# A change to a kernel

A Trainium2 kernel in raw Bass. Each change is traced through the code before it is run; then its result is given, and at the end why.

## The inputs

From the reference program:

~~~python
kernel_name = 'mk_gps_d2_gnn_r8_f0ffe3'
~~~

The reference program's inputs, by name, type and shape:

~~~text
x: float32 [3125, 512]
src: int32 [53125]
dst: int32 [53125]
edge_attr_32: float32 [53125, 32]
edge_attr_4: float32 [53125, 4]
L0_gnn_Wk: float32 [512, 512]
L0_gnn_bk: float32 [512]
L0_gnn_Wq: float32 [512, 512]
L0_gnn_bq: float32 [512]
L0_gnn_Wv: float32 [512, 512]
L0_gnn_bv: float32 [512]
L0_gnn_Wff: float32 [512, 512]
L0_gnn_bff: float32 [512]
L0_mix_qkv_w: float32 [1536, 512]
L0_mix_qkv_b: float32 [1536]
L0_mix_out_w: float32 [512, 512]
L0_mix_out_b: float32 [512]
L0_mix_ln_gamma: float32 [512]
L0_mix_ln_beta: float32 [512]
L0_ffn_Wg: float32 [512, 8]
L0_ffn_bg: float32 [8]
L0_ffn_W1: float32 [8, 512, 256]
L0_ffn_b1: float32 [8, 256]
L0_ffn_W2: float32 [8, 256, 512]
L0_ffn_b2: float32 [8, 512]
L1_gnn_W_pre0: float32 [128, 128]
L1_gnn_b_pre0: float32 [128]
L1_gnn_W_pre1: float32 [128, 128]
L1_gnn_W_nd0: float32 [128, 128]
L1_gnn_b_nd0: float32 [128]
L1_gnn_W_nd1: float32 [128, 128]
L1_gnn_W_g1: float32 [256, 256]
L1_gnn_b_g1: float32 [256]
L1_gnn_W_g2: float32 [256, 256]
L1_gnn_b_g2: float32 [256]
L1_gnn_W_f1: float32 [32, 32]
L1_gnn_W_f2: float32 [32, 512]
L1_gnn_W_s1: float32 [384, 32]
L1_gnn_W_s2: float32 [32, 512]
L1_gnn_W_o0: float32 [128, 128]
L1_gnn_b_o0: float32 [128]
L1_gnn_W_o1: float32 [128, 128]
L1_mix_W_qkv: float32 [1536, 512]
L1_mix_W_proj: float32 [512, 512]
L1_mix_b_proj: float32 [512]
L1_ffn_Wg: float32 [512, 16]
L1_ffn_bg: float32 [16]
L1_ffn_We: float32 [16, 512, 512]
L1_ffn_be: float32 [16, 512]
~~~

## The kernel

This version passes the check below. Parts that the changes do not touch are left out, as marked.

~~~python
from contextlib import ExitStack
import concourse.bass as bass
from concourse import mybir
F32 = mybir.dt.float32
I32 = mybir.dt.int32
BF16 = mybir.dt.bfloat16
F16 = mybir.dt.float16
ALU = mybir.AluOpType
ACT = mybir.ActivationFunctionType
AX = mybir.AxisListType.X
RMAX = bass.bass_isa.ReduceOp.max
P = 128
N = 3125
D = 512
NT = -(-N // P)
NP = NT * P
E = 53125
EU = 16
ET = -(-E // (P * EU)) * EU
# ... lines 20 to 27 left out
SPARE = NP
ACCR = NP + P
NACC = 2
QF = 256
NX0 = 8
NX1 = 16
XS = (2 * NP + NX0 * (P - 1)) // P
XO = -(-XS // 4) * 4
HID = 32
STATS = 7
ST = (ET * P + NT * (P - 1)) // P
# ... lines 39 to 47 left out
def need(eng, sem, value):
    if isinstance(value, int) and value <= 0:
        return
    eng.wait_ge(sem, value)
# ... lines 52 to 61 left out
class Stage:
# ... lines 63 to 72 left out
    def sb(self, name, shape, dt=F32):
        return self.ctx.enter_context(self.nc.sbuf_tensor(f"{self.name}_{name}", shape, dt))
    def ps(self, name, shape, dt=F32):
        return self.ctx.enter_context(self.nc.psum_tensor(f"{self.name}_{name}", shape, dt))
# ... lines 77 to 84 left out
    def did(self, ins):
        self.k += 1
        ins.then_inc(self.sem, 1)
    def wait(self):
        self.eng.wait_ge(self.sem, self.base + self.k)
    def end(self):
        assert self.k == self.per_pass, (self.k, self.per_pass)
def norm_factors(vec, s_step, at, keep, tmp, eps=1e-5):
# ... lines 93 to 103 left out
def lead_rows(vec, s_t, node, count, spare, go, ints):
    vec.tensor_scalar(go[:, 0, :], count[:], 1.0, None, ALU.min).then_inc(s_t, 1)
    vec.tensor_scalar(go[:, 1, :], node[:], -1.0, spare[:], ALU.mult, ALU.add).then_inc(s_t, 1)
# ... lines 107 to 118 left out
def load_consts(nc, io, keep):
    with Stage(nc, "consts") as s:
        ints = s.sb("ints", [P, 2, ET], I32)
        digits, lines = s.sb("digits", [P, 2, ET], I32), s.sb("lines", [P, 2, ET], BF16)
# ... lines 123 to 172 left out
def sort_keys(vec, s_k, s_key, s_cnt, sort, keep):
# ... lines 174 to 176 left out
    def member():
# ... lines 178 to 183 left out
        vec.scalar_tensor_tensor(sort.rec[:, :, 1], sort.group[:], -float(P), sort.key[:], ALU.mult, ALU.add)
        vec.tensor_tensor(sort.member[:], sort.group[:].unsqueeze(1).broadcast_to(wide), over_edges(sort.groups[:]),
                          ALU.is_equal).then_inc(s_k, 1)
# ... lines 187 to 210 left out
    def place(c):
        cols = slice(SORT_W * c, SORT_W * (c + 1))
        at = 14 + 3 * c
# ... lines 214 to 219 left out
        vec.tensor_reduce(sort.pos[:, cols], sort.work[:].rearrange("p g t -> p t g"), AX, ALU.add).then_inc(s_k, 1)
    def rows():
        at = 14 + 3 * SORT_C
        vec.wait_ge(s_k, at)
        vec.tensor_copy(sort.hi[:], sort.pos[:]).then_inc(s_k, 1)
# ... lines 225 to 228 left out
        vec.tensor_scalar(sort.pos[:], sort.lane[:], float(ST), None, ALU.mult).then_inc(s_k, 1)
        vec.wait_ge(s_k, at + 4)
        vec.scalar_tensor_tensor(sort.row[:], sort.hi[:], 1.0 / P, sort.pos[:], ALU.mult, ALU.add).then_inc(s_k, 1)
    def owners():
        at = 14 + 3 * SORT_C + 5
# ... lines 234 to 244 left out
def front0(nc, io, keep):
    with Stage(nc, "f0") as s:
# ... lines 247 to 257 left out
        sort.row = s.sb("row", [P, ET], I32)
# ... lines 259 to 261 left out
        row_now, rec_now = s.sb("row_now", [P, 2, EH], I32), s.sb("rec_now", [P, 2, EH, 2], I32)
        sort.padded = s.sb("padded", [P, NT], I32)
# ... lines 264 to 273 left out
        s_bias, s_up = s.sem("table_biases"), s.sem("sort_constants")
# ... lines 275 to 282 left out
        s_mix, s_y, s_e, s_el, s_v, s_kv, s_q, s_end = (s.sem(n) for n in (
# ... lines 284 to 286 left out
        with nc.Block() as block:
            @block.sync
            def _(sp):
# ... lines 290 to 302 left out
                def tables(i):
                    for j in range(U):
# ... lines 305 to 307 left out
                        for w in range(3):
                            sp.wait_ge(s_rows, 3 * n + w + 1)
                            sp.dma_start(io["att_rows"][w][bass.ds(n * P, P), :], rows[:, w, :]).then_inc(s_store[w], 16)
# ... lines 311 to 323 left out
                def lines(b):
                    for h in range(2):
                        need(sp, s_bc, 4 * (b - 1) + 2 * (h + 1))
                        sp.dma_start(line[:, h, :], slines[:, bass.ds((2 * b + h) * EH * P, EH * P)]).then_inc(s_line[h], 16)
# ... lines 328 to 352 left out
            def _(pool):
                pool.dma_start(upper[:], io["upper"][:, :]).then_inc(s_up, 16)
                pool.dma_start(sort.tiles[:], io["tiles"][0:1, :]).then_inc(s_up, 16)
                pool.wait_ge(s_empty, 16)
                pool.wait_ge(s_k, SORTED)
                def body(b):
                    for h in range(2):
                        need(pool, s_put[h], 16 * EH * b)
                        pool.tensor_copy(row_now[:, h, :], sort.row[:, bass.ds(EU * b + EH * h, EH)])
                        pool.tensor_copy(rec_now[:, h, :, :], sort.rec[:, bass.ds(EU * b + EH * h, EH), :]).then_inc(s_now, 1)
                        pool.wait_ge(s_now, 2 * b + h + 1)
                        for k in range(EH):
                            pool.sem_inc(s_go, 1)
                            pool.indirect_dma_start(
                                io["slots"], bass.IndirectOffsetOnAxis(ap=row_now[:, h, k:k + 1], axis=0), rec_now[:, h, k, :], None,
# ... lines 368 to 370 left out
            def _(vec):
# ... lines 372 to 376 left out
                def norms(n):
                    need(vec, s_tp, 2 * n)
                    need(vec, s_res, n)
                    vec.tensor_scalar(xn[:], keep.X[:, n, :], keep.mean[:, bass.ds(n, 1)],
                                      keep.rstd[:, bass.ds(n, 1)], ALU.subtract, ALU.mult).then_inc(s_xn, 1)
                    vec.wait_ge(s_xn, n + 1)
                    vec.tensor_scalar(xh[:], xn[:], keep.rstd2[:, bass.ds(n, 1)], None, ALU.mult).then_inc(s_xh, 1)
# ... lines 384 to 419 left out
                def count(b, k):
# ... lines 421 to 424 left out
                    vec.scalar_tensor_tensor(junk[:], pd[k // 4 % 2][:, P * (k % 4):P * (k % 4 + 1)],
                                             keep.src[:, bass.ds(t, 1)], lower[:], ALU.is_equal, ALU.mult,
                                             accum_out=keep.count[:, bass.ds(t, 1)]).then_inc(s_cnt, 1)
                def mix_sums(b):
# ... lines 429 to 431 left out
                    vec.tensor_tensor(y[:, 0, :].rearrange("p (c n) -> p c n", c=KC),
                                      acc[0][:].rearrange("p (c n) -> p c n", c=KC),
                                      bq[:].unsqueeze(2).broadcast_to([P, KC, P]), ALU.add).then_inc(s_y, 1)
                    vec.wait_ge(s_mix, 3 * b + 2)
                    vec.tensor_tensor(y[:, 1, :], acc[1][:], bkv[:, 0, :], ALU.add).then_inc(s_y, 1)
# ... lines 437 to 474 left out
            def _(act):
# ... lines 476 to 493 left out
                def mix(b):
                    for k in range(2):
                        act.wait_ge(s_y, 2 * b + k + 1)
# ... lines 497 to 507 left out
            def _(pe):
# ... lines 509 to 524 left out
                def group_counts():
                    pe.wait_ge(s_up, 32)
# ... lines 527 to 554 left out
                def queries(b, k, i):
# ... lines 556 to 558 left out
                    need(pe, s_y, 2 * (b - 1) + 1)
# ... lines 560 to 582 left out
                def mix(i, k):
# ... lines 584 to 590 left out
                    if not last_pass(b):
                        row_product(b, k, 1, s_y, 2 * b)
# ... lines 593 to 607 left out
def owned(nc, engine, keep, b):
    regs = []
    for j in range(SQ):
        _, four = nc.values_load_multi_w_load_instructions(
            keep.owner[0:1, bass.ds(SB * b + 4 * j, 4)], engines=[engine], min_val=0, max_val=NT - 1,
# ... lines 613 to 615 left out
def scores0(nc, io, keep):
    with Stage(nc, "s0") as s:
        ix = s.sb("ix", [P, SB], I32)
# ... lines 619 to 631 left out
        with nc.Block() as block:
            @block.sync
            def _(sp):
                sp.dma_start(neg[:], io["neg"][:, :]).then_inc(s_neg, 16)
                lines = io["loc_l"].rearrange("(q a) p -> q (a p)", a=4)
                def body(b):
                    for j in range(SQ):
                        need(sp, s_bc, SQ * (b - 1) + j + 1)
                        sp.dma_start(line[:, j, :], lines[bass.ds(SQ * b + j, 1), :]).then_inc(s_line[j], 16)
                passes(sp, SN, body)
            @block.gpsimd
            def _(pool):
                def body(b):
                    for k in range(SB):
# ... lines 646 to 650 left out
                        pool.indirect_dma_start(
                            krow[:, k % SS, :], None, io["att_rows"][1],
                            bass.IndirectOffsetOnAxis(ap=ix[:, k:k + 1], axis=0),
# ... lines 654 to 656 left out
            def _(vec):
# ... lines 658 to 663 left out
                def score(t, k):
                    vec.wait_ge(s_prod, t + 1)
                    vec.tensor_reduce(keep.att[:, bass.ds(t, 1), :].rearrange("p t h -> p (t h)"),
# ... lines 667 to 676 left out
            def _(act):
                act.wait_ge(s_neg, 16)
                def indices(b, h):
                    need(act, s_att, SB * (b - 1) + SS * (h + 1))
                    act.activation(ix[:, SS * h:SS * (h + 1)], keep.slot[:, bass.ds(SB * b + SS * h, SS), 0], ACT.Copy).then_inc(s_ix[h], 1)
# ... lines 682 to 724 left out
def weights0(nc, io, keep):
    with Stage(nc, "w0") as s:
# ... lines 727 to 730 left out
        with nc.Block() as block:
# ... lines 732 to 740 left out
            def _(vec):
                vec.tensor_scalar(empty[:], keep.loc[:], float(P), -1e30, ALU.is_ge, ALU.mult).then_inc(s_t, 1)
# ... lines 743 to 749 left out
def messages0(nc, io, keep):
    with Stage(nc, "m0") as s:
        ix = s.sb("ix", [P, SB], I32)
        vrow = s.sb("vrow", [P, SS, D])
        numbers = s.sb("numbers", [P, P])
# ... lines 755 to 761 left out
        with nc.Block() as block:
            @block.sync
            def _(sp):
                sp.dma_start(numbers[:], io["numbers"][:, :]).then_inc(s_num, 16)
            @block.gpsimd
            def _(pool):
                def body(b):
                    for k in range(SB):
# ... lines 770 to 774 left out
                        pool.indirect_dma_start(
                            vrow[:, k % SS, :], None, io["att_rows"][2],
                            bass.IndirectOffsetOnAxis(ap=ix[:, k:k + 1], axis=0),
# ... lines 778 to 780 left out
            def _(vec):
                vec.memset(keep.acc[:], 0.0).then_inc(s_clear, 1)
                vec.wait_ge(s_clear, 1)
                def message(b, k):
# ... lines 785 to 787 left out
                    weights = keep.att[:, bass.ds(t, 1), :].rearrange("p t h -> p (t h)")
# ... lines 789 to 803 left out
            def _(act):
                act.wait_ge(s_num, 16)
                def indices(b, h):
                    need(act, s_mm, SB * (b - 1) + SS * (h + 1))
                    act.activation(ix[:, SS * h:SS * (h + 1)], keep.slot[:, bass.ds(SB * b + SS * h, SS), 0], ACT.Copy).then_inc(s_ix[h], 1)
                def equals(b, j):
                    q = SQ * b + j
                    need(act, s_same, q if j == 0 else q - 1)
                    for a in range(4):
                        ins = act.activation(away[:, j % 2, a, :], numbers[:], ACT.Abs, bias=keep.loc[:, bass.ds(4 * q + a, 1)])
# ... lines 814 to 827 left out
            def _(pe):
                def body(b):
                    for k in range(SB):
# ... lines 831 to 835 left out
                        mine = same[:, k // 4, k % 4, :]
                        pe.matmul(pm[k % 4][:, 0:D], mine, vrow[:, k % SS, :], start=True, stop=True)
                        pe.matmul(pm[k % 4][:, D:ACCW], mine, keep.att[:, bass.ds(t, 1), :].rearrange("p t h -> p (t h)"),
                                  start=True, stop=True).then_inc(s_mm, 1)
                passes(pe, SN, body)
def leads1(nc, io, keep):
    with Stage(nc, "w1") as s:
        spare = s.sb("spare", [P, 1])
        go = s.sb("go", [P, 2, ET])
        ints = s.sb("ints", [P, ET], I32)
        s_in, s_t, s_out = s.sem("spare"), s.sem("steps"), s.sem("out")
        with nc.Block() as block:
            @block.sync
            def _(sp):
                sp.dma_start(spare[:], io["spare"][:, :]).then_inc(s_in, 16)
                sp.wait_ge(s_t, LEAD_STEPS)
                sp.dma_start(io["lead_ix1"][:, :], ints[:]).then_inc(s_out, 16)
                sp.wait_ge(s_out, 16)
            @block.vector
            def _(vec):
                vec.wait_ge(s_in, 16)
                lead_rows(vec, s_t, keep.src, keep.count, spare, go, ints)
# ... lines 858 to 868 left out
def merge0(nc, io, keep):
    with Stage(nc, "g0") as s:
# ... lines 871 to 880 left out
        with nc.Block() as block:
# ... lines 882 to 899 left out
            def _(vec):
                st, sm = Steps(vec, s_st, 2), Steps(vec, s_sm, 2)
                def norm_edges(i, j):
# ... lines 903 to 905 left out
                    st.did(vec.scalar_tensor_tensor(z[:, 0, :], den, 0.0, den, ALU.is_equal, ALU.add))
# ... lines 907 to 988 left out
                        for c in range(KC):
                            ins = pe.matmul(pout[j % 2][:], aT[:, j, P * c:P * (c + 1)], W[:, c, :], start=False, stop=c == KC - 1)
                        ins.then_inc(s_mm, 1)
                        if not last_tile(n):
                            mixed(*nxt)
                passes(pe, NB, body)
def norm_rows(nc, io, keep, name):
    with Stage(nc, name) as s:
        tmp = s.sb("tmp", [P, 2, NT])
        s_v, s_r = s.sem("steps"), s.sem("roots")
        with nc.Block() as block:
            @block.vector
            def _(vec):
                at = norm_factors(vec, s_v, 0, keep, tmp)
                vec.wait_ge(s_r, 1)
                vec.reciprocal(keep.rstd[:], keep.rstd[:]).then_inc(s_v, 1)
                vec.wait_ge(s_v, at + 1)
            @block.scalar
            def _(act):
                act.wait_ge(s_v, STATS)
                act.activation(keep.rstd[:], keep.rstd[:], ACT.Sqrt).then_inc(s_r, 1)
def gates0(nc, io, keep):
    with Stage(nc, "r0") as s:
        RING = 2 * U
        GW = U * P // 2
# ... lines 1014 to 1020 stand in the diff
        place, pick, part = s.sb("place", [P, NT, NX0]), s.sb("pick", [P, 2, NT, NX0]), s.sb("part", [P, 2, NT, NX0])
        chosen, count = s.sb("chosen", [P, NX0, NT]), s.sb("count", [P, NX0, NT])
        upto, total, base, size, start = (s.sb(n, [P, w]) for n, w in (
# ... lines 1024 to 1029 stand in the diff
        rank, eq = s.sb("rank", [P, NT, NX0 * NX0]), s.sb("eq", [P, NT, NX0 * NX0])
        here, mine = s.sb("here", [P, RING, P]), s.sb("mine", [P, RING, XS])
        tp = [s.ps(f"tp{k}", [P, D]) for k in range(U)]
        pl = s.ps("pl", [NX0, D])
        pg = s.ps("pg", [P, NT * NX0])
        pc = s.ps("pc", [P, D])
        s_w, s_up, s_xn, s_tp, s_xT, s_l, s_lT, s_g, s_e, s_v = (s.sem(n) for n in (
            "weights", "constants", "normed", "transposed", "xT", "logits", "logitsT", "turned", "exps", "steps"))
        s_const, s_p, s_total, s_cnt, s_hot, s_in, s_x = (s.sem(n) for n in (
            "ones", "place_steps", "expert_totals", "expert_counts", "one_hots", "tokens_put", "expert_weights"))
        s_row = [s.sem(f"row_out{k}") for k in range(RING)]
        with nc.Block() as block:
            @block.sync
            def _(sp):
                sp.dma_start(wg[:], io["wg0"].rearrange("(c p) n -> p c n", p=P)).then_inc(s_w, 16)
                sp.dma_start(bg[:], io["bg0"][:, :]).then_inc(s_w, 16)
# ... lines 1046 to 1052 stand in the diff
                for e in range(NX0):
                    sp.dma_start(keep.w1[:, e], io["w1"][e].rearrange("(c p) n -> p c n", p=P)).then_inc(s_x, 16)
                for e in range(NX0):
                    sp.dma_start(keep.w2[:, e], io["w2"][e].rearrange("(c p) n -> p c n", p=P)).then_inc(s_x, 16)
                sp.dma_start(keep.b1[:].rearrange("p e n -> p (e n)"), io["b1"][0].partition_broadcast(P)).then_inc(s_x, 16)
                sp.dma_start(keep.b2[:].rearrange("p e n -> p (e n)"), io["b2"][0].partition_broadcast(P)).then_inc(s_x, 16)
                for k in range(RING):
                    sp.wait_ge(s_row[k], 16 * len(range(k, NT, RING)))
                sp.wait_ge(s_x, 16 * (2 * NX0 + 2))
            @block.vector
            def _(vec):
                vec.memset(ones[:], 1.0).then_inc(s_const, 1)
                vec.memset(zero[:], 0.0)
                for n in range(NT):
                    k = n % RING
                    need(vec, s_tp, n - RING + 1)
                    need(vec, s_row[k], 16 * (n // RING))
                    vec.tensor_scalar(xn[:, k, :], keep.X[:, n, :], keep.mean[:, n:n + 1], keep.rstd[:, n:n + 1],
                                      ALU.subtract, ALU.mult).then_inc(s_xn, 1)
                st = Steps(vec, s_v, 0)
                st.begin(0)
                def over(x):
                    return x.unsqueeze(2).broadcast_to([P, NT, NX0])
                vec.wait_ge(s_w, 48)
                vec.wait_ge(s_g, 1)
                logits = pg[:].rearrange("p (t e) -> p t e", e=NX0)
# ... lines 1079 to 1088 left out
                wide = [P, NT, NX0, NX0]
                r4, e4 = (x[:].rearrange("p t (a b) -> p t a b", b=NX0) for x in (rank, eq))
                this, other = g[:].unsqueeze(3).broadcast_to(wide), g[:].unsqueeze(2).broadcast_to(wide)
                st.did(vec.tensor_tensor(r4, other, this, ALU.is_gt))
                st.did(vec.tensor_tensor(e4, other, this, ALU.is_equal))
                st.wait()
                st.did(vec.tensor_tensor(eq[:], eq[:], lower8[:].unsqueeze(1).broadcast_to([P, NT, NX0 * NX0]), ALU.mult))
# ... lines 1096 to 1103 left out
                for k in range(2):
                    at.did(vec.tensor_scalar(pick[:, k], place[:], float(k), None, ALU.is_equal))
                at.wait()
                flat = "p e t -> p (e t)"
                at.did(vec.tensor_tensor_scan(count[:].rearrange(flat), chosen[:].rearrange(flat),
                                              zero[:].broadcast_to([P, NX0 * NT]), 0.0, ALU.add, ALU.add))
                at.did(vec.memset(upto[:, 0:1], 0.0))
                at.wait()
                at.did(vec.tensor_copy(upto[:, 1:NX0 + 1], count[:, :, NT - 1]))
                at.wait()
                vec.tensor_tensor(total[:], upto[:, 1:NX0 + 1], upto[:, 0:NX0], ALU.subtract).then_inc(s_total, 1)
                vec.wait_ge(s_cnt, 1)
                at.did(vec.tensor_scalar(padded[:], pc[:, NX0:2 * NX0], P - 1.0, None, ALU.add))
                at.did(vec.tensor_tensor(base[:], pc[:, 0:NX0], upto[:, 0:NX0], ALU.subtract))
# ... lines 1118 to 1122 left out
                at.did(vec.tensor_tensor_scan(start[:], size[:], zero[:].broadcast_to([P, NX0]), 0.0, ALU.add, ALU.add))
                at.wait()
                at.did(vec.tensor_tensor(start[:], start[:], size[:], ALU.subtract))
                at.wait()
                at.did(vec.scalar_tensor_tensor(base[:], base[:], -1.0, start[:], ALU.add, ALU.add))
                at.wait()
                at.did(vec.tensor_tensor(count[:], count[:], base[:].unsqueeze(2).broadcast_to([P, NX0, NT]), ALU.add))
                at.wait()
                by_token = count[:].rearrange("p e t -> p t e")
                for k in range(2):
                    at.did(vec.tensor_tensor(part[:, k], pick[:, k], by_token, ALU.mult))
                at.wait()
                at.did(vec.tensor_reduce(pos[:], part[:], AX, ALU.add))
                at.wait()
                at.did(vec.tensor_copy(keep.pos[:], pos[:]))
                at.wait()
                at.did(vec.tensor_scalar(rows[:], keep.pos[:], P - 1, None, ALU.bitwise_and))
                at.wait()
                at.did(vec.tensor_copy(row[:], rows[:]))
                at.wait()
                at.did(vec.tensor_tensor(tile[:], pos[:], row[:], ALU.subtract))
                at.wait()
                at.did(vec.tensor_scalar(tile[:], tile[:], 1.0 / P, None, ALU.mult))
                at.wait()
                vec.wait_ge(s_up, 48)
                for n in range(NT):
                    for k in range(2):
# ... lines 1150 to 1156 stand in the diff
                at.wait()
                vec.tensor_reduce(keep.gates[:], part[:], AX, ALU.add)
                span = [1, XO, NX0]
                at.did(vec.tensor_tensor(reached[:], numbers[0:1, 0:XO].unsqueeze(2).broadcast_to(span),
                                         start[0:1].unsqueeze(1).broadcast_to(span), ALU.is_ge))
                at.wait()
                at.did(vec.tensor_reduce(owner[:], reached[:], AX, ALU.add))
# ... lines 1164 to 1170 stand in the diff
                act.wait_ge(s_w, 48)
                for i in range(NB):
                    for j in range(U):
                        act.wait_ge(s_tp, U * i + j + 1)
                        need(act, s_l, 2 * (i - 1))
                        act.activation(xT[:, i % 2, :, P * j:P * (j + 1)], tp[j][:].rearrange("p (c n) -> p c n", c=KC),
                                       ACT.Copy).then_inc(s_xT, 1)
                    for h in range(2):
                        q = 2 * i + h
                        act.wait_ge(s_l, q + 1)
                        act.activation(lgT[:, q * GW:(q + 1) * GW], pl[:, 0:GW], ACT.Identity, bias=bg[:]).then_inc(s_lT, 1)
                act.wait_ge(s_v, 2)
                act.activation(g[:], g[:], ACT.Exp).then_inc(s_e, 1)
            @block.tensor
            def _(pe):
                pe.wait_ge(s_w, 48)
                for i in range(NB):
                    for j in range(U):
                        n = U * i + j
                        pe.wait_ge(s_xn, n + 1)
                        need(pe, s_xT, n - U + 1)
                        for c in range(KC):
                            cols = slice(P * c, P * (c + 1))
                            ins = pe.transpose(tp[j][:, cols], xn[:, n % RING, cols], keep.ident[:])
                        ins.then_inc(s_tp, 1)
                    pe.wait_ge(s_xT, U * (i + 1))
# ... lines 1197 to 1204 left out
                for n in range(NT):
                    ins = pe.transpose(pg[:, NX0 * n:NX0 * (n + 1)], lgT[:, P * n:P * (n + 1)], keep.ident[0:NX0, 0:NX0])
                ins.then_inc(s_g, 1)
                pe.wait_ge(s_const, 1)
                pe.wait_ge(s_up, 48)
                pe.wait_ge(s_total, 1)
                pe.matmul(pc[:, 0:NX0], upper[:], total[:], start=True, stop=True)
                pe.matmul(pc[:, NX0:2 * NX0], ones[:], total[:], start=True, stop=True).then_inc(s_cnt, 1)
                for q in range(2 * NT):
                    pe.wait_ge(s_hot, q + 1)
                    pe.matmul(pc[:, 2 * NX0:2 * NX0 + XS], here[:, q % RING, :], mine[:, q % RING, :],
                              start=q == 0, stop=q == 2 * NT - 1).then_inc(s_in, 1)
def expert_regs(nc, engine, keep, n):
    _, four = nc.values_load_multi_w_load_instructions(
        keep.expert_of[0:1, n:n + 4], engines=[engine], min_val=0, max_val=NX0 - 1,
        skip_runtime_bounds_check_because="each owner counts the starts of 8 experts that a tile has reached, less one, and the first starts at 0")
    return four
def experts0(nc, io, keep):
    with Stage(nc, "e0") as s:
        FC = QF // P
        RX, RY, RG = 6, 4, 8
        xrow, xT = s.sb("xrow", [P, RX, D]), s.sb("xT", [P, 2, D])
        pre, hid, hT = (s.sb(n, [P, 2, QF]) for n in ("pre", "hid", "hT"))
        y, back = s.sb("y", [P, RY, D]), s.sb("back", [P, RG, D])
        tp, py = ([s.ps(f"{n}{k}", [P, D]) for k in range(2)] for n in ("tp", "py"))
        ph, tg = ([s.ps(f"{n}{k}", [P, D]) for k in range(2)] for n in ("ph", "tg"))
        zero = s.sb("zero", [P, 2 * D])
        s_zero, s_z = s.sem("zero"), s.sem("sums_cleared")
        s_x, s_out, s_back = ([s.sem(f"{n}{k}") for k in range(r)] for n, r in (("gathered", RX), ("row_out", RY), ("row_back", RG)))
        s_tp, s_xT, s_h, s_pre, s_hid, s_tg, s_hT, s_mm, s_y, s_a0, s_a1 = (s.sem(n) for n in (
            "transposed", "xT", "hidden", "biased", "gelus", "gelusT", "hT", "products", "rows", "first_added", "second_added"))
# ... lines 1236 to 1263 stand in the diff
                def first(n):
                    if n % 4 == 0:
                        expert.extend(expert_regs(nc, mybir.EngineType.DVE, keep, n))
                    vec.wait_ge(s_h, n + 1)
                    need(vec, s_hid, n - 1)
                    vec.tensor_tensor(pre[:, n % 2, :], ph[n % 2][:, 0:QF], keep.b1[:, expert[n], :], ALU.add).then_inc(s_pre, 1)
                def second(n):
                    vec.wait_ge(s_mm, n + 1)
                    need(vec, s_out[n % RY], 16 * (n // RY))
                    vec.tensor_tensor(y[:, n % RY, :], py[n % 2][:], keep.b2[:, expert[n], :], ALU.add).then_inc(s_y, 1)
                for n in range(XS + 2):
                    if n < XS:
                        first(n)
                    if n >= 2:
                        second(n - 2)
                def add(n, k):
                    q = 2 * n + k
                    vec.wait_ge(s_back[q % RG], 16 * (q // RG + 1))
                    if k == 1:
                        vec.wait_ge(s_a0, n + 1)
                    vec.scalar_tensor_tensor(keep.X[:, n, :], back[:, q % RG, :], keep.gates[:, k, n:n + 1], keep.X[:, n, :],
                                             ALU.mult, ALU.add).then_inc(s_a1 if k else s_a0, 1)
                for n in range(NT + 2):
                    if n < NT:
                        add(n, 0)
                    if 1 <= n <= NT:
                        add(n - 1, 1)
                    if n >= 2:
                        vec.wait_ge(s_a1, n - 1)
                        vec.bn_stats(keep.stats[:, n - 2, :], keep.X[:, n - 2, :])
            @block.scalar
            def _(act):
# ... lines 1296 to 1310 left out
                for n in range(XS + 1):
                    if n >= 1:
                        gelu(n - 1)
                    if n + 1 < XS:
# ... lines 1315 to 1319 left out
            def _(pe):
                expert = []
                def turn(n):
                    pe.wait_ge(s_x[n % RX], 16 * (n // RX + 1))
                    need(pe, s_xT, n - 1)
                    for c in range(KC):
                        cols = slice(P * c, P * (c + 1))
                        ins = pe.transpose(tp[n % 2][:, cols], xrow[:, n % RX, cols], keep.ident[:])
# ... lines 1328 to 1344 left out
                def output(n):
                    pe.wait_ge(s_hT, n + 1)
                    need(pe, s_y, n - 1)
# ... lines 1348 to 1352 left out
                for n in range(XS + 2):
                    if n + 1 < XS:
                        turn(n + 1)
                    if n < XS:
                        hidden(n)
                    if 1 <= n <= XS:
# ... lines 1359 to 1361 left out
def tables1(nc, io, keep):
    with Stage(nc, "t1") as s:
# ... lines 1364 to 1384 left out
        with nc.Block() as block:
            @block.sync
            def _(sp):
# ... lines 1388 to 1394 left out
                def body(i):
# ... lines 1396 to 1399 left out
                    sp.dma_start(by_d[:, bass.ds(U * i, U), :], drow[:]).then_inc(s_rout, 16)
                    sp.wait_ge(s_prow, U * (i + 1))
                    sp.wait_ge(s_row, U * (i + 1))
                    sp.dma_start(by_s[:, bass.ds(U * i, U), :], srow[:]).then_inc(s_rout, 16)
# ... lines 1404 to 1415 left out
            def _(vec):
                def body(i):
                    for j in range(U):
# ... lines 1419 to 1421 left out
                        vec.tensor_scalar(xn[:, j, :], keep.X[:, n, :], keep.mean[:, bass.ds(n, 1)],
                                          keep.rstd[:, bass.ds(n, 1)], ALU.subtract, ALU.mult).then_inc(s_xn, 1)
# ... lines 1424 to 1653 left out
def edges1(nc, io, keep):
    with Stage(nc, "m1") as s:
        S, R, B = EU, 4, 4
# ... lines 1657 to 1662 left out
        ig, il = s.sb("ig", [P, 2, 2, EH], I32), s.sb("il", [P, 2, EH], I32)
# ... lines 1664 to 1688 left out
        with nc.Block() as block:
            @block.sync
            def _(sp):
                lines = io["src_l"].rearrange("k p t -> k (p t)")
                def body(b):
                    for h in range(2):
                        cols = bass.ds((2 * b + h) * EH * P, EH * P)
# ... lines 1696 to 1705 left out
                        sp.dma_start(il[:, h, :], io["lead_ix1"][:, bass.ds(EU * b + EH * h, EH)]).then_inc(s_il[h], 16)
                passes(sp, EB, body)
            @block.gpsimd
            def _(pool):
                def gather(b, k):
                    t = EU * b + k
                    if k % EH == 0:
                        pool.wait_ge(s_ig[k // EH], 32 * (b + 1))
                    need(pool, s_msg, t - S + 1)
                    need(pool, s_h, 4 * b + k // 4 - 1)
                    pool.sem_inc(s_go, 1)
                    for n, row, table in ((0, drow[:, k % SD, :], io["drow"]), (1, srow[:, k % S, :], io["srow"])):
                        pool.indirect_dma_start(
                            row, None, table,
                            bass.IndirectOffsetOnAxis(ap=ig[:, k // EH, n, k % EH:k % EH + 1], axis=0),
                        ).then_inc(s_g[k % S], 16)
                def scatter(b, k):
# ... lines 1723 to 1729 left out
                    pool.indirect_dma_start(
                        io["acc1"][k % NACC], bass.IndirectOffsetOnAxis(ap=il[:, k // EH, k % EH:k % EH + 1], axis=0),
                        out[:, k % R, :], None, compute_op=ALU.add,
                    ).then_inc(s_add[k % R], 16)
                def body(b):
                    for k in range(EU):
                        if there := at(b, k + GATHER):
                            gather(*there)
                        if there := at(b, k - 3):
                            scatter(*there)
                for k in range(GATHER):
                    gather(0, k)
# ... lines 1742 to 1748 left out
            def _(vec):
# ... lines 1750 to 1765 left out
                def equals(b, k):
# ... lines 1767 to 1769 left out
                    vec.tensor_tensor(same[:, k // B % 2], pd[:].rearrange("p (a n) -> p a n", a=B),
                                      keep.src[:, bass.ds(B * q, B)].unsqueeze(2).broadcast_to([P, B, P]),
                                      ALU.is_equal).then_inc(s_same, 1)
# ... lines 1773 to 1940 left out
def merge1(nc, io, keep):
    with Stage(nc, "g1") as s:
# ... lines 1943 to 1951 left out
        with nc.Block() as block:
            @block.sync
            def _(sp):
                def body(i):
                    for j in range(U):
# ... lines 1957 to 1959 left out
                        rows = bass.ds(n * P, P)
# ... lines 1961 to 2063 left out
def route1(nc, io, keep):
    with Stage(nc, "r1") as s:
        xn, xT = s.sb("xn", [P, U, D]), s.sb("xT", [P, U, D])
        sums = s.sb("sums", [P, NT, KC])
        wg, bg, order = s.sb("wg", [P, KC, NX1]), s.sb("bg", [P, NX1]), s.sb("order", [P, NX1])
# ... lines 2069 to 2073 left out
        s_out = [s.sem(f"xT_out{j}") for j in range(U)]
        with nc.Block() as block:
            @block.sync
            def _(sp):
# ... lines 2078 to 2080 left out
                def body(i):
                    for j in range(U):
                        sp.wait_ge(s_xT, U * i + j + 1)
                        sp.dma_start(io["xhT"][U * i + j], xT[:, j, :]).then_inc(s_out[j], 16)
                passes(sp, NB, body)
                for j in range(U):
                    sp.wait_ge(s_out[j], 16 * NB)
            @block.scalar
            def _(act):
                def body(i):
                    for j in range(U):
                        n = U * i + j
                        act.wait_ge(s_tp, n + 1)
                        need(act, s_out[j], 16 * i)
# ... lines 2095 to 2100 left out
            def _(vec):
                vec.tensor_tensor(keep.rstd[:], keep.rstd[:], keep.valid[:], ALU.mult).then_inc(s_f, 1)
                vec.wait_ge(s_f, 1)
                def body(i):
                    for j in range(U):
                        n = U * i + j
                        need(vec, s_tp, n - U + 1)
                        vec.tensor_scalar(xn[:, j, :], keep.X[:, n, :], keep.mean[:, bass.ds(n, 1)],
                                          keep.rstd[:, bass.ds(n, 1)], ALU.subtract, ALU.mult).then_inc(s_xn, 1)
# ... lines 2110 to 2136 left out
                st.did(vec.tensor_scalar(pick[:, 0, :], l[:], keep.gate[:], float(NX1), ALU.is_lt, ALU.mult))
# ... lines 2138 to 2161 left out
def linear1(nc, io, keep):
    with Stage(nc, "l1") as s:
# ... lines 2164 to 2166 left out
        s_w, s_mm, s_y, s_o = s.sem("weights"), s.sem("products"), s.sem("biased"), s.sem("rows")
        s_x = [s.sem(f"xT_in{j}") for j in range(U)]
        s_out = [s.sem(f"out{j}") for j in range(U)]
        with nc.Block() as block:
            @block.sync
            def _(sp):
                e = sp.value_load(keep.expert[0:1, 0:1], min_val=0, max_val=NX1 - 1)
                sp.dma_start(W[:], io["we"][bass.ds(e, 1)].rearrange("a (c p) n -> p (a c) n", p=P)).then_inc(s_w, 16)
                sp.dma_start(be[:], io["be"][bass.ds(e, 1)].rearrange("a n -> (a n)").partition_broadcast(P)).then_inc(s_w, 16)
# ... lines 2176 to 2182 left out
            def _(pe):
                pe.wait_ge(s_w, 32)
                def body(i):
                    for j in range(U):
                        n = U * i + j
                        pe.wait_ge(s_x[j], 16 * (i + 1))
                        need(pe, s_y, n - U + 1)
# ... lines 2190 to 2194 left out
            def _(vec):
                vec.wait_ge(s_w, 32)
                def body(i):
                    for j in range(U):
# ... lines 2199 to 2201 left out
                        vec.tensor_tensor(y[:, j, :], pout[j][:], be[:], ALU.add).then_inc(s_y, 1)
                        vec.wait_ge(s_y, n + 1)
                        need(vec, s_out[j], 16 * i)
# ... lines 2205 to 2208 left out
            def _(act):
                def body(i):
                    for j in range(U):
# ... lines 2212 to 2214 left out
                        act.dma_start(io["out"][bass.ds(P * n, rows), :], out[0:rows, j, :]).then_inc(s_out[j], 16)
                passes(act, NB, body)
                for j in range(U):
                    act.wait_ge(s_out[j], 16 * NB)
class Kept:
    pass
def program(nc, io, stop=99):
    with Stage(nc, "keep") as s:
        keep = Kept()
        keep.X = s.sb("x", [P, NT, D])
        keep.ident = s.sb("ident", [P, P])
        keep.stats = s.sb("stats", [P, NT, 6])
        keep.mean, keep.rstd, keep.rstd2 = (s.sb(n, [P, NT]) for n in ("mean", "rstd", "rstd2"))
        keep.valid = s.sb("valid", [P, NT])
        keep.src = s.sb("src", [P, ET])
# ... lines 2230 to 2235 left out
        with Stage(nc, "keep0") as s0:
            keep.kv, keep.ksum = s0.sb("kv", [P, KC, P]), s0.sb("ksum", [P, KC, 2])
            keep.slot, keep.loc, keep.owner = s0.sb("slot", [P, ST, 2], I32), s0.sb("loc", [P, ST]), s0.sb("owner", [1, ST], I32)
            keep.sort = Kept()
            with ExitStack() as early:
                keep.sort.rec = early.enter_context(nc.sbuf_tensor("sort_rec", [P, ET, 2], I32))
                keep.sort.key, keep.sort.idx, keep.sort.hi, keep.sort.lane = (
                    early.enter_context(nc.sbuf_tensor(f"sort_{n}", [P, ET], I32)) for n in ("key", "idx", "hi", "lane"))
                keep.sort.group, keep.sort.pos = (early.enter_context(nc.sbuf_tensor(f"sort_{n}", [P, ET], F32)) for n in ("group", "pos"))
            keep.att = s0.sb("att", [P, ST, H])
            with Stage(nc, "queries") as s1:
                keep.count = s1.sb("count", [P, ET])
                with ExitStack() as early:
                    keep.sort.member, keep.sort.rank = (early.enter_context(nc.sbuf_tensor(f"sort_{n}", [P, NT, ET], F16)) for n in ("member", "rank"))
                    keep.sort.work = early.enter_context(nc.sbuf_tensor("sort_work", [P, NT, SORT_W], F32))
                    keep.sort.tiles, keep.sort.owner = (early.enter_context(nc.sbuf_tensor(f"sort_{n}", [1, ST], F32)) for n in ("tiles", "owner"))
                with ExitStack() as early:
                    keep.sort.reached = early.enter_context(nc.sbuf_tensor("sort_reached", [1, ST, NT], F16))
                keep.Q = s1.sb("q", [P, NT, D])
                run(front0)
                run(leads1)
                run(scores0)
            run(weights0)
            with Stage(nc, "sums") as s2:
                keep.acc = s2.sb("acc", [P, NT, ACCW])
                run(messages0)
                run(merge0)
        run(norm_rows, "n0")
        with Stage(nc, "keep2") as s2:
# ... lines 2265 to 2270 stand in the diff
        run(norm_rows, "n1")
        run(tables1)
        with Stage(nc, "keep3") as s3:
            keep.kv, keep.ksum = s3.sb("kv", [P, KC, P]), s3.sb("ksum", [P, KC, 2])
            run(mixer1)
            run(edges1)
            run(merge1)
        run(norm_rows, "n2")
        with Stage(nc, "keep4") as s4:
            keep.gate, keep.expert = s4.sb("gate", [P, 1]), s4.sb("expert", [P, 1], I32)
            run(route1)
            run(linear1)
        return keep
def layouts(a, np):
    f = np.float32
    pad = ET * P - E
    def bc(v):
        return np.broadcast_to(v, (P, v.shape[-1]))
    def cols(v):
        return v.reshape(-1, P).T
    def blocks(v):
        return v.reshape(EB, EU, P).transpose(0, 2, 1)
    src = np.pad(a["src"], (0, pad), mode="edge")
    dst = np.pad(a["dst"], (0, pad), mode="edge")
    src_to = np.pad(a["src"], (0, pad), constant_values=NP - 1)
    qkv = a["L0_mix_qkv_w"].T
    order = np.concatenate([np.arange(P), (P + np.arange(D - P).reshape(P, 3).T).reshape(-1)])
    return {
        "x": np.pad(a["x"], ((0, NP - N), (0, 0))),
        "ident": np.eye(P, dtype=f),
        "valid": (np.arange(NP).reshape(NT, P).T < N).astype(f),
        "dst_sort": np.pad(a["dst"], (0, pad), constant_values=NP + P - 1).reshape(P, ET),
        "groups": bc(np.arange(NT, dtype=f)),
        "tiles": np.arange(ST, dtype=f)[None, :],
        "upper": (np.arange(P)[:, None] < np.arange(P)).astype(f),
        "empty": np.tile(np.array([0, 2 * P - 1], np.int32), (P, ST)),
        "neg": -np.arange(P, dtype=f)[:, None],
        "numbers": bc(np.arange(P, dtype=f)),
        "src_rows": src_to.reshape(P, ET),
        "src_cols": src_to.reshape(ET, P).T,
        "w_att": np.stack([a["L0_gnn_Wq"], a["L0_gnn_Wk"], a["L0_gnn_Wv"]]),
        "b_att": bc(np.concatenate([a["L0_gnn_bq"], a["L0_gnn_bk"], a["L0_gnn_bv"]])),
        "gamma": cols(a["L0_mix_ln_gamma"]),
        "beta": cols(a["L0_mix_ln_beta"]),
        "dst_ix": blocks(dst),
        "src_ix": blocks(src),
        "half": (np.arange(P)[:, None] // DH == np.arange(2)).astype(f),
        "lower": (np.arange(P)[:, None] > np.arange(P)).astype(f),
        "spare": (SPARE + np.arange(P, dtype=f))[:, None],
        "w_mix0": qkv,
        "bq_mix0": cols(a["L0_mix_qkv_b"][:D]),
        "bkv_mix0": bc(a["L0_mix_qkv_b"][D:]),
        "b_res": bc(a["L0_gnn_bff"]),
        "b_res2": bc(a["L0_mix_out_b"]),
        "w_ff": a["L0_gnn_Wff"],
        "w_out0": a["L0_mix_out_w"].T,
        "wg0": a["L0_ffn_Wg"],
        "bg0": a["L0_ffn_bg"][:, None],
        "lower8": bc((np.arange(NX0)[:, None] > np.arange(NX0)).astype(f).reshape(-1)),
        "w1": a["L0_ffn_W1"],
# ... lines 2331 to 2337 stand in the diff
        "w_nd1": a["L1_gnn_W_nd1"],
        "w_g1": a["L1_gnn_W_g1"],
        "w_g2": a["L1_gnn_W_g2"],
        "b_g": np.stack([cols(a["L1_gnn_b_g1"]), cols(a["L1_gnn_b_g2"])], 1),
        "b_pre0": a["L1_gnn_b_pre0"][:, None],
        "b_nd0": bc(a["L1_gnn_b_nd0"]),
        "w_s1": a["L1_gnn_W_s1"],
        "w_s2": a["L1_gnn_W_s2"],
        "w_f1": a["L1_gnn_W_f1"],
        "w_f2": a["L1_gnn_W_f2"],
        "attr": np.pad(a["edge_attr_32"], ((0, pad), (0, 0))).T,
        "sh": np.pad(a["edge_attr_4"], ((0, pad), (0, 0))).reshape(ET, P, 4).transpose(1, 0, 2).reshape(P, ET * 4),
        "w_o0": a["L1_gnn_W_o0"],
        "w_o1": a["L1_gnn_W_o1"],
        "b_o0": bc(np.pad(a["L1_gnn_b_o0"], (0, D - P))),
        "w_mix1": a["L1_mix_W_qkv"].T[order],
        "w_proj": a["L1_mix_W_proj"].T[:, order],
        "b_proj": bc(a["L1_mix_b_proj"]),
        "wg1": a["L1_ffn_Wg"],
        "bg1": bc(a["L1_ffn_bg"]),
        "order": bc(np.arange(NX1, dtype=f)),
        "we": a["L1_ffn_We"],
        "be": a["L1_ffn_be"],
    }
SCRATCH = {
# ... lines 2363 to 2369 stand in the diff
def tensors(nc, arrays):
    io = {name: nc.dram_tensor(f"in_{name}", v.shape, mybir.dt.from_np(v.dtype), kind="ExternalInput").ap()
          for name, v in arrays.items()}
    for name, shape in SCRATCH.items():
        io[name] = nc.dram_tensor(f"mid_{name}", shape, F32, kind="Internal").ap()
    for name, count, shape in (("att_rows", 3, [NP, D]), ("acc1", NACC, [ACCR, D])):
        io[name] = [nc.dram_tensor(f"mid_{name}{k}", shape, F32, kind="Internal").ap() for k in range(count)]
    io["src_l"] = nc.dram_tensor("mid_src_l", [2, P, ET], BF16, kind="Internal").ap()
    io["loc_l"] = nc.dram_tensor("mid_loc_l", [ST, P], BF16, kind="Internal").ap()
    io["slots"] = nc.dram_tensor("mid_slots", [P * ST, 2], I32, kind="Internal").ap()
    io["lead_ix1"] = nc.dram_tensor("mid_lead_ix1", [P, ET], I32, kind="Internal").ap()
    io["out"] = nc.dram_tensor("out_0", [N, D], F32, kind="ExternalOutput").ap()
    return io
def kernel(**inputs):
    import numpy as np
    import concourse.bacc as bacc
    from concourse.bass_utils import run_bass_kernel_spmd
    given = {name: np.asarray(v) for name, v in inputs.items()}
    arrays = {name: np.ascontiguousarray(v) for name, v in layouts(given, np).items()}
    nc = bacc.Bacc("TRN2", target_bir_lowering=False, num_devices=1)
    program(nc, tensors(nc, arrays))
    r = run_bass_kernel_spmd(nc, [{f"in_{name}": v for name, v in arrays.items()}], core_ids=[0])
    return r.results[0]["out_0"]
~~~

## The check

Each version is built for the chip and then run in the instruction-level simulator with its race detector on. The run must end, and the outputs must be finite and agree with the reference within bounds. A version can fail by a data race, a semaphore race, a deadlock, NaN or inf, wrong values, a read of memory that it has not written, or a refusal by the build. The simulator fills memory that was never written with NaN and refuses most reads of bytes that still belong to an earlier tile.

## Change 1, to the kernel above

~~~diff
--- before.py
+++ after.py
@@ -1014,7 +1014,7 @@
         xn = s.sb("xn", [P, RING, D])
         wg, bg, lower8 = s.sb("wg", [P, KC, NX0]), s.sb("bg", [NX0, 1]), s.sb("lower8", [P, NX0 * NX0])
         upper, ones, zero = s.sb("upper", [P, P]), s.sb("ones", [P, P]), s.sb("zero", [P, 1])
-        numbers, tokens = s.sb("numbers", [P, P]), s.sb("tokens", [P, NT])
+        numbers, tokens = s.sb("numbers", [P, P]), s.sb("tokens", [P, 2, NT])
         lgT = s.sb("lgT", [NX0, NP])
         g = s.sb("g", [P, NT, NX0])
         m = s.sb("m", [P, NT])
@@ -1024,6 +1024,7 @@
             ("upto", NX0 + 1), ("total", NX0), ("base", NX0), ("size", NX0), ("start", NX0)))
         padded, rows = s.sb("padded", [P, NX0], I32), s.sb("rows", [P, 2, NT], I32)
         pos, row, tile = (s.sb(n, [P, 2, NT]) for n in ("pos", "row", "tile"))
+        second = s.sb("second", [P, XS])
         reached, owner = s.sb("reached", [1, XO, NX0]), s.sb("owner", [1, XO])
         with ExitStack() as early:
             xT = early.enter_context(nc.sbuf_tensor("r0_xT", [P, 2, KC, U * P], F32))
@@ -1046,7 +1047,7 @@
                 sp.dma_start(lower8[:], io["lower8"][:, :]).then_inc(s_w, 16)
                 sp.dma_start(upper[:], io["upper"][:, :]).then_inc(s_up, 16)
                 sp.dma_start(numbers[:], io["numbers"][:, :]).then_inc(s_up, 16)
-                sp.dma_start(tokens[:], io["tokens"][:, :]).then_inc(s_up, 16)
+                sp.dma_start(tokens[:].rearrange("p k t -> p (k t)"), io["tokens"][:, :]).then_inc(s_up, 16)
                 for n in range(NT):
                     sp.wait_ge(s_xn, n + 1)
                     sp.dma_start(io["xn"][P * n:P * (n + 1), :], xn[:, n % RING, :]).then_inc(s_row[n % RING], 16)
@@ -1150,7 +1151,7 @@
                         q = 2 * n + k
                         need(vec, s_in, q - RING + 1)
                         vec.tensor_scalar(here[:, q % RING, :], numbers[:], row[:, k, n:n + 1], None, ALU.is_equal)
-                        vec.tensor_scalar(mine[:, q % RING, :], numbers[:, 0:XS], tile[:, k, n:n + 1], tokens[:, n:n + 1],
+                        vec.tensor_scalar(mine[:, q % RING, :], numbers[:, 0:XS], tile[:, k, n:n + 1], tokens[:, k, n:n + 1],
                                           ALU.is_equal, ALU.mult).then_inc(s_hot, 1)
                 at.did(vec.tensor_tensor(part[:], pick[:], g[:].unsqueeze(1).broadcast_to([P, 2, NT, NX0]), ALU.mult))
                 at.did(vec.tensor_scalar(start[:], start[:], 1.0 / P, None, ALU.mult))
@@ -1164,7 +1165,13 @@
                 at.wait()
                 at.did(vec.tensor_scalar(keep.expert_of[:], owner[:], -1.0, None, ALU.add))
                 vec.wait_ge(s_in, 2 * NT)
-                at.did(vec.tensor_copy(keep.token_of[:], pc[:, 2 * NX0:2 * NX0 + XS]))
+                to = pc[:, 2 * NX0:2 * NX0 + XS]
+                at.did(vec.tensor_copy(keep.row_of[:], to))
+                at.did(vec.tensor_scalar(second[:], to, float(NP), -float(NP), ALU.is_gt, ALU.mult))
+                at.wait()
+                at.did(vec.scalar_tensor_tensor(second[:], to, -1.0, second[:], ALU.add, ALU.add))
+                at.wait()
+                at.did(vec.tensor_scalar(keep.token_of[:], second[:], 0.0, None, ALU.max))
                 at.wait()
             @block.scalar
             def _(act):
@@ -1236,28 +1243,32 @@
         with nc.Block() as block:
             @block.sync
             def _(sp):
-                for n in range(XS):
-                    sp.wait_ge(s_y, n + 1)
-                    sp.dma_start(io["ys"][P * n:P * (n + 1), :], y[:, n % RY, :]).then_inc(s_out[n % RY], 16)
+                for k in range(RY):
+                    sp.wait_ge(s_out[k], 16 * len(range(k, XS, RY)))
+                for n in range(NT):
+                    for k in range(2):
+                        q = 2 * n + k
+                        need(sp, s_a1 if k else s_a0, n - RG // 2 + 1)
+                        at = 1 + k * NP + n * P
+                        sp.dma_start(back[:, q % RG, :], io["ys"][at:at + P, :]).then_inc(s_back[q % RG], 16)
             @block.gpsimd
             def _(pool):
                 pool.memset(zero[:], 0.0).then_inc(s_zero, 1)
-                for n in range(XS):
+                def gather(n):
                     need(pool, s_tp, n - RX + 1)
                     pool.indirect_dma_start(
                         xrow[:, n % RX, :], None, io["xn"],
                         bass.IndirectOffsetOnAxis(ap=keep.token_of[:, n:n + 1], axis=0),
                     ).then_inc(s_x[n % RX], 16)
-                for k in range(RY):
-                    pool.wait_ge(s_out[k], 16 * len(range(k, XS, RY)))
-                for n in range(NT):
-                    for k in range(2):
-                        q = 2 * n + k
-                        need(pool, s_a1 if k else s_a0, n - RG // 2 + 1)
-                        pool.indirect_dma_start(
-                            back[:, q % RG, :], None, io["ys"],
-                            bass.IndirectOffsetOnAxis(ap=keep.pos[:, k, n:n + 1], axis=0),
-                        ).then_inc(s_back[q % RG], 16)
+                for n in range(RX - 2):
+                    gather(n)
+                for n in range(XS):
+                    if n + RX - 2 < XS:
+                        gather(n + RX - 2)
+                    pool.wait_ge(s_y, n + 1)
+                    pool.indirect_dma_start(
+                        io["ys"], bass.IndirectOffsetOnAxis(ap=keep.row_of[:, n:n + 1], axis=0), y[:, n % RY, :], None,
+                    ).then_inc(s_out[n % RY], 16)
             @block.vector
             def _(vec):
                 expert = []
@@ -2265,6 +2276,7 @@
             keep.w1, keep.w2 = s2.sb("w1", [P, NX0, KC, QF]), s2.sb("w2", [P, NX0, QF // P, D])
             keep.b1, keep.b2 = s2.sb("b1", [P, NX0, QF]), s2.sb("b2", [P, NX0, D])
             keep.gates, keep.pos = s2.sb("gates", [P, 2, NT]), s2.sb("pos", [P, 2, NT], I32)
+            keep.row_of = s2.sb("row_of", [P, XS], I32)
             keep.token_of, keep.expert_of = s2.sb("token_of", [P, XS], I32), s2.sb("expert_of", [1, XO], I32)
             run(gates0)
             run(experts0)
@@ -2331,7 +2343,7 @@
         "b1": a["L0_ffn_b1"].reshape(1, -1),
         "w2": a["L0_ffn_W2"],
         "b2": a["L0_ffn_b2"].reshape(1, -1),
-        "tokens": np.arange(NP, dtype=f).reshape(NT, P).T,
+        "tokens": 1 + np.arange(2 * NP, dtype=f).reshape(2 * NT, P).T,
         "w_pre0": a["L1_gnn_W_pre0"],
         "w_pre1": a["L1_gnn_W_pre1"],
         "w_nd0": a["L1_gnn_W_nd0"],
@@ -2363,7 +2375,7 @@
     "xhT": [NT, P, D],
     "qT": [NT, P, D],
     "xn": [NP, D],
-    "ys": [XS * P, D],
+    "ys": [2 * NP + 1, D],
     "srow": [NP, SW],
     "drow": [NP, DW],
 }
~~~

### Trace

**Step 1. Inventory.**
- Sizes: NT = 25, NP = 3200, XS = (6400 + 1016) // 128 = 57, XO = 60. U and NB are not printed; RING = 2 * U.
- `tokens` grows to [P, 2, NT]. Its DMA view is flattened, and the host array becomes 1..6400 in 50 columns.
- `second` [P, XS] is new in `gates0`. `keep.row_of` [P, XS] I32 is new in "keep2".
- `mine` takes `tokens[:, k, n:n + 1]`.
- The tail of `gates0` writes `row_of`, `second` and `token_of` from `pc`.
- `experts0`: SP loses the stores and takes the waits on `s_out` and plain loads of `back`. Pool interleaves gathers with scatters into `io["ys"]`.
- `ys` has 2 * NP + 1 = 6401 rows.

**Step 2. Token numbers.** `1 + np.arange(2 * NP).reshape(2 * NT, P).T` has shape [128, 50]. Column c = 25k + t on partition p holds 1 + 3200k + 128t + p. `rearrange("p k t -> p (k t)")` has the same order. Three DMAs still raise `s_up` to 48, which Vector and PE wait for. First value: k=0, t=0, p=0 gives 1. Middle: k=1, t=0, p=0 gives 3201. Last: 6400. The one-hot product adds one nonzero value per occupied slot, and 6400 is exact in fp32. The operand is a [P, 1] fp32 scalar like `tile`.

**Step 3. Decoding.** Do both decoded numbers match? `to > 3200` times -3200 is 0 for 1..3200 and -3200 for 3201..6400. Then `(to + -1.0) + second` gives 0..3199 in both halves. An empty slot has `to` = 0, so `second` = -1 and the max gives token 0. `row_of` is 0 there. So each real (token, choice) has its own row 1..6400, and all empty slots share row 0.

Legality: each instruction takes at most one PSUM tensor, `to`, and `second` is in SBUF. Vector may read PSUM. `vec.wait_ge(s_in, 2 * NT)` covers the last matmul into `pc`. An `at.wait()` stands between each write of `second` and its reader. The last `at.wait()` covers `token_of`, and the earlier one covers `row_of`. The in-place update touches the same element. The constructor of `at` is not printed; no `end()` for it appears in the tail.

**Step 4. Space.** Growth is 100 + 228 + 228 = 556 bytes. Is `gates0` near the limit?
- Printed "keep": 51200 + 512 + 600 + 300 + 100 + ET*4 = 1664, total 54376.
- "keep2": 32768 + 32768 + 8192 + 16384 + 200 + 200 + 228 + 228 + 240 = 91208.
- `gates0` depends on U. With NB * U = 25 and U = 5: xn 20480, lgT 12800, the other constants with g and m 3028, `place` through `count` 5600, the small ones 3384 including `second` and `reached`, and xT 20480; total 65772.
- `rank`, `eq`, `here`, `mine` take 20200 bytes and follow the closed `early` scope, so they fit over xT.

The sum is 211356 against about 212,800, leaving about 1,450 bytes before padding and before lines 2230 to 2235, which are left out. The old sum was 210800. Only an unseen remainder in a 556-byte window would turn a fit into a refusal. That risk is small but open.

**Step 5. Pool order against PE and Vector.** Can the new interleaving stall? RX = 6: gathers 0..3 go out first. At n=0 Pool issues gather 4 (`need(s_tp, -1)` is skipped), then waits for `s_y` >= 1. `second(0)` comes after `first(2)`, so PE has to reach `hidden(2)`, preceded by `turn(3)`, which needs gather 3; it is issued. At n=20 gather 24 needs `s_tp` >= 19, turn 18; `s_y` = 20 is already met and implies later turns. Then `s_y` >= 21 needs turns up to 23, and gathers up to 24 are out. At n=52 gather 56 is the last; n=53..56 only scatter. No cycle closes.

**Step 6. Rings.** `xrow` slot n % 6 is rewritten after turn n-6 through `need(pool, s_tp, n - RX + 1)`. `y` slot n % 4 is rewritten after `need(vec, s_out[n % RY], 16 * (n // RY))`: for n=4 this is 16, scatter 0 complete. So scatters n and n-4 never share a semaphore in flight, and no partial count can mix. The scatter reads y after `pool.wait_ge(s_y, n + 1)`.

**Step 7. Reading back.** SP waits `16 * len(range(k, XS, RY))`: 15 scatters for k=0, 14 for k=1..3, 57 in all. All rows have then landed. The loads take 1 + 3200k + 128n; the last is 3329 + 3072 - 128 + 0 = 6273.

Correction by direct sum: 1 + 3200 + 3072 = 6273, ending at 6401, exactly the tensor's end. `back` slot q % 8 is freed by the add of n-4 with the same k: `n - RG // 2 + 1` = n-3. At n=4, k=1, `s_a1` >= 1 is required, and that is the add of n=0. Row 0 is never read, and rows 1..6400 each get one write.

Partition p of block n, choice k, is token 128n + p, which matches `keep.gates[:, k, n:n + 1]`. Values agree.

**Step 8. Row 0.** Do two scatters write the same bytes unordered? Empty slots occur in each expert's last tile and in wholly empty trailing tiles. At most 57 tiles exist and at least 50 are used, so several trailing tiles may be empty. Scatters n-1 and n can be in flight together: `s_out` and the y ring order only n-4 and older. Issue on one Pool queue is not completion order; the Trainium skill's page "DMA: Bandwidth & Descriptors" says that nothing orders DMAs across the engines, and that a repeated index in one scatter keeps one writer's data.

So row 0 does receive unordered writes. The value has no effect, since no load starts below row 1. Whether the race detector compares the runtime rows of indirect writes is something the Trainium skill does not say. The printed scatter in `front0` issues EH scatters per wait into one tensor, so whole-tensor overlap of same-queue scatters is evidently accepted. That does not settle equal rows. This is the one live concern.

**Step 9. Removed lines.** SP's stores and Pool's `s_out` waits went together; the waits moved to SP. Pool's first memset with `s_zero` stays. The index `keep.pos` is no longer read by DMA but still feeds `rows`.

**Step 10. Weighing.** Values, bounds, counts and ring reuse all close. The riskiest new access is the load of `ys` after indirect scatters, closed by `sp.wait_ge(s_out[k], 16 * len(range(k, XS, RY)))`. The possible failures are, first, a report on the shared dump row 0, and then a space refusal inside a narrow window. Forecast: it should pass, with the row 0 writes as the main doubt.

Verdict before the run: it passes the check (chance of passing: 66 in 100).

### Result

The version failed with a data race.

~~~text
RaceCondition: Single-core race (core 0)
WRITE(mid_ys) without proper synchronization with prior op WRITE(mid_ys) that updates e0_row_out1 to 224, but this WRITE only waited on e0_row_out1 >= 208 since its last clear or decrement (1180 increments before that are not counted). Both are SDMA packets (numbered per (queue, engine) ring, over the whole run, in the order their producers registered them): prior is packets on SWDGE queue 0 (qPoolDynamic) engines 4,5,6,7,8,9,10,11,12,13,14,15 (#1410 on engine 0); current is packets on SWDGE queue 0 (qPoolDynamic) engines 0,1,2,3,4,5,6,7,8,9,10,11,12,13,14,15 (#1411 on engine 0): the two DMAs  [cut]
Prior Instruction I-9469 :  PL DMACopy out=[dt.float32@mid_ys_set:[[512, 6401], [1, 512]]] in=[dt.float32@e0_y_set+512:[[2048, 128], [1, 512]], dt.int32@keep2_row_of_set+53:[[57, 128], [1, 1]], R[Pool_last_index_9467]] queue=qPoolDynamic mode=Copy oob_is_err=True cce_op=AluOpType.bypass single_packet=False ant_dge_precooked=False  update:S[e0_row_out1]+=16
Current Instruction I-9473 :  PL DMACopy out=[dt.float32@mid_ys_set:[[512, 6401], [1, 512]]] in=[dt.float32@e0_y_set+1024:[[2048, 128], [1, 512]], dt.int32@keep2_row_of_set+54:[[57, 128], [1, 1]], R[Pool_last_index_9471]] queue=qPoolDynamic mode=Copy oob_is_err=True cce_op=AluOpType.bypass single_packet=False ant_dge_precooked=False  update:S[e0_row_out2]+=16
~~~

## Trying a fix

Step 8 found it: scatter 53 raises `e0_row_out1` to 224, but scatter 54, which raises `e0_row_out2`, has seen only 208, scatter 49. Both write row 0 of `mid_ys`. A repair must order each scatter after the one before; the message is cut after "the two DMAs".

~~~diff
--- before.py
+++ after.py
@@ -1267,4 +1267,5 @@
                         gather(n + RX - 2)
                     pool.wait_ge(s_y, n + 1)
+                    need(pool, s_out[(n - 1) % RY], 16 * ((n - 1) // RY + 1))
                     pool.indirect_dma_start(
                         io["ys"], bass.IndirectOffsetOnAxis(ap=keep.row_of[:, n:n + 1], axis=0), y[:, n % RY, :], None,
~~~

Scatter 54 now waits for `s_out[1]` at 224, the full count of scatter 53; at n = 0 the value is 0 and `need` skips it. The next increment of that semaphore comes from scatter n + 3, issued after the wait, so no count races. Scatter n - 1 depends on nothing later, so no cycle forms, and no space is added. Repeated row 0 inside one scatter remains; earlier partly empty tiles drew no report. The uncertain part is a hidden fault in the loads. Chance of passing: 88 in 100.

The patched version passed the check.

The run confirms that ordering the scatters removes the report; the patched version was not run on a chip. It gives up the overlap of up to four scatters, also where two share no row, so it adds more order than needed. "A repair must order each scatter" is too strong: separate rows for empty slots would also do. That "earlier partly empty tiles drew no report" rests on an occupancy which no printed line shows.

## Why change 1 failed

Nothing orders DMAs across the engines except a completed semaphore, by the Trainium skill's page "DMA: Bandwidth & Descriptors". Before the change, plain stores to `io["ys"][P * n:P * (n + 1), :]` wrote disjoint rows, so no order among them was needed. On a chip row 0 is disputed but never read, since loads begin at row 1, so only the checker objects (not run).

The trace in hindsight. The forecast before the change's run was wrong, though step 8 reached the cause: "row 0 does receive unordered writes". It then leaned on `front0`, calling overlap of scatters on one queue "evidently accepted". That observation concerns scatters into one tensor, and the step itself said it did not settle equal rows. Step 10 nevertheless forecast a pass, and wrongly called the load of `ys` the riskiest new access: that load is ordered by the `s_out` waits, while neighbouring scatters were not ordered among themselves.

The check as stated fails a data race and makes no exception for bytes that nobody reads. At most 57 tiles with as few as 50 full ones leave room for empty tiles at the end. Those printed facts give the race whenever an empty tile follows one with an empty slot.

Step 4's space doubt was no fault: the patched version keeps the change's 556 bytes, adds none, and builds. The value, bounds and ring arithmetic of steps 2, 3, 5, 6 and 7 recounts correctly.

To carry over. When plain stores become indirect scatters, work out the index of the padding slots too. If several scatters in flight share a dump row, this check reports a race even though nobody reads that row.
